# A change to a kernel

A Trainium2 kernel in Tile for eight cores. Each change is traced through the code before it is run; then its result is given, and at the end why.

## The reference

~~~python
import numpy as np
import jax
import jax.numpy as jnp
def _softmax(x, axis=-1):
    return jax.nn.softmax(x, axis=axis)
def _gelu(x):
    return jax.nn.gelu(x, approximate=True)
def _silu(x):
    return jax.nn.silu(x)
def _sigmoid(x):
    return jax.nn.sigmoid(x)
def _layernorm(x, axis=-1, eps=1e-05):
    m = jnp.mean(x, axis=axis, keepdims=True)
    v = jnp.var(x, axis=axis, keepdims=True)
    return (x - m) / jnp.sqrt(v + eps)
def _scatter_add(tgt, idx, src, axis=0):
    return tgt.at[idx].add(src)
def _segment_sum(src, seg, n):
    return jax.ops.segment_sum(src, seg, n)
kernel_name = 'mk_adaln_ffn_d1_seqx_r4_bf0c65'
def setup_float32(seed: int=0):
    np.random.seed(seed)
    _w = jnp.asarray
    def _rec_inputs():
        import jax
        import jax.numpy as jnp
        _rk = jax.random.key(0)
        x = -0.000125 + 0.9999 * jax.random.normal(jax.random.fold_in(_rk, 1), (32, 64, 1024), jnp.float32)
        _lenS = 64 - jax.random.randint(jax.random.fold_in(_rk, 7), (32,), 0, max(1, 64 // 4) + 1, jnp.int32)
        _lenS2 = 64 - jax.random.randint(jax.random.fold_in(_rk, 8), (32,), 0, max(1, 64 // 4) + 1, jnp.int32)
        cond_128 = 0.0061147 + 1.02565 * jax.random.normal(jax.random.fold_in(_rk, 11), (32, 128), jnp.float32)
        fside_S_0 = -0.022604 + 0.987366 * jax.random.normal(jax.random.fold_in(_rk, 12), (64,), jnp.float32)
        return (x, cond_128, fside_S_0)
    x, cond_128, fside_S_0 = _rec_inputs()
    def _L0_cond_setup():
        import jax, jax.numpy as jnp
        import numpy as np
        from jax import lax
        N, C_IN, L = (32, 64, 1024)
        C_OUT, K, GROUPS = (64, 9, 4)
        C_DIM, PAD, STRIDE = (128, 4, 1)
        key = jax.random.key(0)
        k1, k2, k3, k4, k5 = jax.random.split(key, 5)
        x = jax.random.normal(k1, (N, C_IN, L), dtype=jnp.float32)
        c = jax.random.normal(k2, (N, C_DIM), dtype=jnp.float32)
        weight = jax.random.normal(k3, (C_OUT, C_IN // GROUPS, K), dtype=jnp.float32)
        c_weight = jax.random.normal(k4, (C_OUT, C_DIM), dtype=jnp.float32)
        bias = jax.random.normal(k5, (C_OUT,), dtype=jnp.float32)
        return {'x': x, 'c': c, 'weight': weight, 'c_weight': c_weight, 'bias': bias}
    _L0_cond_all = _L0_cond_setup()
    _L0_cond_in = {k: v for k, v in _L0_cond_all.items() if k in ('weight', 'c_weight')}
    del _L0_cond_all
    def _L0_ffn_setup():
        import jax, jax.numpy as jnp
        import numpy as np
        IN_F = 1024
        OUT_F = 1024
        RANK = 8
        NUM_EXPERTS = 64
        TOP_K = 16
        ROUTER_DIM = 16
        ALPHA = 32
        SCALING = ALPHA / TOP_K
        BOTTLENECK = NUM_EXPERTS * RANK
        key = jax.random.key(0)
        ks = jax.random.split(key, 5)
        x = jax.random.normal(ks[0], (4, 1024, IN_F), dtype=jnp.float32)
        bound_a = float(np.sqrt(6.0 / IN_F))
        A_w = jax.random.uniform(ks[1], (BOTTLENECK, IN_F), jnp.float32, -bound_a, bound_a)
        B_w = jax.random.normal(ks[2], (OUT_F, BOTTLENECK), dtype=jnp.float32) * 0.02
        Wq_w = jax.random.normal(ks[3], (ROUTER_DIM, IN_F), dtype=jnp.float32) * 0.02
        keys = jax.random.normal(ks[4], (NUM_EXPERTS, ROUTER_DIM), dtype=jnp.float32) * 0.01
        return {'x': x, 'A_w': A_w, 'B_w': B_w, 'Wq_w': Wq_w, 'keys': keys}
    _L0_ffn_all = _L0_ffn_setup()
    _L0_ffn_in = {k: v for k, v in _L0_ffn_all.items() if k in ('A_w', 'B_w', 'Wq_w', 'keys')}
    del _L0_ffn_all
    return {'x': x, 'cond_128': cond_128, 'fside_S_0': fside_S_0, 'L0_cond_weight': _L0_cond_in['weight'], 'L0_cond_c_weight': _L0_cond_in['c_weight'], 'L0_ffn_A_w': _L0_ffn_in['A_w'], 'L0_ffn_B_w': _L0_ffn_in['B_w'], 'L0_ffn_Wq_w': _L0_ffn_in['Wq_w'], 'L0_ffn_keys': _L0_ffn_in['keys']}
def reference_float32(x, cond_128, fside_S_0, L0_cond_weight, L0_cond_c_weight, L0_ffn_A_w, L0_ffn_B_w, L0_ffn_Wq_w, L0_ffn_keys):
    import jax
    import jax.numpy as jnp
    def _L0_cond_ref(x, c, weight, c_weight, bias):
        import jax, jax.numpy as jnp
        import numpy as np
        from jax import lax
        N, C_IN, L = (32, 64, 1024)
        C_OUT, K, GROUPS = (64, 9, 4)
        C_DIM, PAD, STRIDE = (128, 4, 1)
        out = lax.conv_general_dilated(x, weight, window_strides=(STRIDE,), padding=[(PAD, PAD)], dimension_numbers=('NCH', 'OIH', 'NCH'), feature_group_count=GROUPS)
        ctx = jnp.einsum('nd,od->no', c, c_weight)
        out = out + ctx[:, :, None] + bias[None, :, None]
        return out
    def _L0_ffn_ref(x, A_w, B_w, Wq_w, keys):
        import jax, jax.numpy as jnp
        import numpy as np
        IN_F = 1024
        OUT_F = 1024
        RANK = 8
        NUM_EXPERTS = 64
        TOP_K = 16
        ROUTER_DIM = 16
        ALPHA = 32
        SCALING = ALPHA / TOP_K
        BOTTLENECK = NUM_EXPERTS * RANK
        q = jnp.einsum('bsd,rd->bsr', x, Wq_w)
        scores = jnp.einsum('bsr,er->bse', q, keys)
        top_vals, top_idx = jax.lax.top_k(scores, TOP_K)
        top_w = jax.nn.softmax(top_vals, axis=-1)
        gate = jnp.sum(jax.nn.one_hot(top_idx, NUM_EXPERTS, dtype=top_w.dtype) * top_w[..., None], axis=-2)
        z = jnp.einsum('bsd,nd->bsn', x, A_w)
        z = z.reshape(*z.shape[:-1], NUM_EXPERTS, RANK)
        z_gated = (z * gate[..., None]).reshape(*z.shape[:-2], BOTTLENECK)
        out = jnp.einsum('bsn,on->bso', z_gated, B_w) * SCALING
        return out
    x = x + _L0_ffn_ref(_L0_cond_ref(x, cond_128, L0_cond_weight, L0_cond_c_weight, fside_S_0), L0_ffn_A_w, L0_ffn_B_w, L0_ffn_Wq_w, L0_ffn_keys)
    return x
_drawn_inputs = setup_float32
def setup_float32(seed=0):
    import zlib
    import numpy as np
    out = dict(_drawn_inputs(seed))
    spreads = {}
    factors = {}
    for name, (base, spread) in spreads.items():
        noise = np.random.default_rng([zlib.crc32(name.encode()), seed]).standard_normal(out[name].shape)
        drawn = base * np.exp(spread * noise) if base else spread * noise
        out[name] = jnp.asarray(drawn.astype(out[name].dtype))
    for name, factor in factors.items():
        out[name] = (out[name] * factor).astype(out[name].dtype)
    return out
def setup_inputs():
    return {k: jnp.asarray(v).astype(jnp.bfloat16) for k, v in setup_float32(0).items()}
def reference(**inputs):
    out = reference_float32(**{k: v.astype(jnp.float32) for k, v in inputs.items()})
    return jax.tree.map(lambda v: v.astype(jnp.bfloat16), out)
~~~

## The kernel

This version passes the check below.

~~~python
import concourse.bass as bass
import concourse.tile as tile
from concourse import mybir
from concourse.libnrt import PhysicalAddress, logical_to_physical_core_id
from concourse.kernels.custom_comms.operand import get_peer_info
from concourse.masks import make_identity
BF = mybir.dt.bfloat16
F16 = mybir.dt.float16
F32 = mybir.dt.float32
ALU = mybir.AluOpType
ACTF = mybir.ActivationFunctionType
ET = mybir.EngineType
R = 8
NB = 4
L = 1024
HS = 2.0 ** -6
MS = 2.0 ** 8
XW = L + 8
NP = 4
N_WARM = 6
def input_shard_spec():
    ranks = ("core_a", "core_b", "hbm")
    return {"x": (ranks, None, None), "cond_128": (ranks, None)}
def kernel(tc, ins, outs):
    nc = tc.nc
    x, cond, bias = ins["x"], ins["cond_128"], ins["fside_S_0"]
    cw, ccw = ins["L0_cond_weight"], ins["L0_cond_c_weight"]
    A, B = ins["L0_ffn_A_w"], ins["L0_ffn_B_w"]
    Wq, keys = ins["L0_ffn_Wq_w"], ins["L0_ffn_keys"]
    out = outs[0]
    with (
        tc.sbuf_pool(name="consts", bufs=1) as cp,
        tc.sbuf_pool(name="work", bufs=2) as wp,
        tc.psum_pool(name="ps", bufs=1) as pp,
        tc.manual_schedule(engines={ET.PE, ET.SP, ET.Activation, ET.DVE}),
    ):
        xc = [cp.tile([128, 2, XW], BF, name=f"xc{i}") for i in range(2)]
        w_sb = cp.tile([64, 144], BF, name="w_sb")
        a_sb = cp.tile([128, 4, 1024], BF, name="a_sb")
        Av = A[:, :].rearrange("(p rr) d -> p rr d", rr=4)
        nc.sync.dma_start(a_sb[:, 0, :], Av[:, 0, :])
        nc.scalar.dma_start(w_sb[:], cw[:, :, :].rearrange("o c k -> o (c k)"))
        for xt in xc:
            nc.vector.memset(xt[:, :, 0:4], 0.0)
            nc.vector.memset(xt[:, :, L + 3:XW], 0.0)
        dummy = cp.tile([128, 512], BF, name="dummy")
        nc.vector.memset(dummy[:], 0.0)
        xv = x[:, :, :].rearrange("n c l -> c n l")
        def load_x(n0):
            for t in range(2):
                nc.sync.dma_start(xc[n0 // 2][t:128:2, :, 4 - t:4 - t + L], xv[:, n0:n0 + 2, :])
        b_sb = cp.tile([1, 64], BF, name="b_sb")
        cc_sb = cp.tile([68, 128], BF, name="cc_sb")
        keys_sb = cp.tile([64, 16], BF, name="keys_sb")
        wq_sb = cp.tile([16, 1024], BF, name="wq_sb")
        bw_sb = cp.tile([128, 8, 512], BF, name="bw_sb")
        xr = cp.tile([128, 2, 1024], BF, name="xr")
        Bv = B[:, :].rearrange("(ob p) n -> p ob n", p=128)
        xrv = x[:, :, :].rearrange("(t n) c l -> (n c) t l", t=2)
        def load_b(ob):
            nc.sync.dma_start(bw_sb[:, ob:ob + 2, :], Bv[:, ob:ob + 2, :])
        load_x(0)
        nc.scalar.dma_start(cc_sb[0:64, :], ccw[:, :])
        nc.sync.dma_start(a_sb[:, 1, :], Av[:, 1, :])
        nc.sync.dma_start(keys_sb[:], keys[:, :])
        nc.sync.dma_start(a_sb[:, 2, :], Av[:, 2, :])
        nc.sync.dma_start(wq_sb[:], Wq[:, :])
        nc.sync.dma_start(a_sb[:, 3, :], Av[:, 3, :])
        load_b(0)
        nc.sync.dma_start(xr[:, 0, :], xrv[:, 0, :])
        load_b(2)
        load_x(2)
        load_b(4)
        load_b(6)
        nc.sync.dma_start(xr[:, 1, :], xrv[:, 1, :])
        ident = cp.tile([128, 128], BF, name="ident")
        make_identity(nc, ident[:])
        nc.gpsimd.dma_start(cc_sb[64:68, :], cond[:, :])
        nc.gpsimd.dma_start(b_sb[:], bias[:].unsqueeze(0))
        ones = cp.tile([1, 128], BF, name="ones")
        nc.vector.memset(ones[:], 1.0)
        tiny = cp.tile([1, 1], F32, name="tiny")
        nc.scalar.activation(tiny[:], ones[:, 0:1], ACTF.Exp)
        w4 = cp.tile([64, 10, 16, 2], BF, name="w4")
        nc.vector.memset(w4[:, 0, :, 0], 0.0)
        nc.vector.memset(w4[:, 9, :, 1], 0.0)
        wv = w_sb[:].rearrange("o (c k) -> o k c", k=9)
        nc.vector.tensor_scalar_mul(w4[:, 1:10, :, 0], wv, HS)
        nc.vector.tensor_scalar_mul(w4[:, 0:9, :, 1], wv, HS)
        def warm(k, nm, tag):
            t = pp.tile([128, 512], F32, name=nm, tag=tag)
            for i in range(k):
                nc.tensor.matmul(t[:], lhsT=dummy[:, 0:128], rhs=dummy[:], start=True, stop=True)
        ht = cp.tile([128, 8, NB * 64], F16, name="ht")
        cb = cp.tile([128, NB, 64], F32, name="cb")
        def conv_tiles():
            return [pp.tile([128, 2, 8, 16], F32, name=f"cv{g}", tag=f"C{g}") for g in range(4)]
        def conv(ps, n0, n):
            for i, s in enumerate([2, 4, 0, 6, -2, 8, -4, 10]):
                q0, q1 = max(0, 2 - s), min(7, 11 - s)
                for g in range(4):
                    r = slice(g * 32, (g + 1) * 32)
                    nc.tensor.matmul(
                        ps[g][:, n, q0:q1 + 1, :].rearrange("m q o -> m (q o)"),
                        lhsT=xc[n0 // 2][r, n, s + 4:s + 5 + 8 * 127:8],
                        rhs=vr[r, s - 2 + q0:s - 1 + q1, :],
                        start=(i == 0), stop=(i == 7), skip_group_check=True,
                        tile_position=(g * 32, 0),
                    )
        def conv_evac(ps, n0, gs=range(4)):
            for g in gs:
                dst = ht[:, :, n0 * 64:(n0 + 2) * 64].rearrange("m q (n o) -> m n q o", n=2)
                c = cb[:, n0:n0 + 2, g * 16:(g + 1) * 16]
                nc.vector.tensor_tensor(
                    out=dst[:, :, :, g * 16:(g + 1) * 16], in0=ps[g][:],
                    in1=c.unsqueeze(2).to_broadcast([128, 2, 8, 16]), op=ALU.add,
                )
        at = [cp.tile([128, 8, 128], BF, name=f"at{r}") for r in range(4)]
        bt = [cp.tile([128, 4, 256], BF, name=f"bt{h}") for h in range(NP)]
        av = a_sb[:].rearrange("j r (m p) -> j r p m", p=8)
        bv = bw_sb[:].rearrange("o b (j r) -> o b r j", r=4)
        def tr_a(rr, tag):
            tp = pp.tile([128, 8, 128], BF, name="tp", tag=tag)
            for q in range(8):
                nc.tensor.transpose(tp[:, q, :], av[:, rr, 7 - q, :], ident[:])
            return tp
        def ev_a(rr, tp, eng):
            eng(at[rr][:], tp[:])
        def tr_b(ob, tag):
            tp = pp.tile([128, 4, 256], BF, name="tpb", tag=tag)
            for r in range(4):
                for i in range(2):
                    nc.tensor.transpose(
                        tp[:, r, i * 128:(i + 1) * 128], bv[:, ob + i, r, :], ident[:])
            return tp
        def ev_b(ob, tp, eng):
            eng(bt[ob // 2][:], tp[:])
        act, dve = nc.scalar.copy, nc.vector.tensor_copy
        zg = cp.tile([128, 4, NB * 64], BF, name="zg")
        y = cp.tile([128, 2, NP, 256], BF, name="y")
        ybuf = cp.tile([128, R - 1, 2, NP, 256], BF, name="ybuf")
        def scores(t):
            tok = slice(t * 128, (t + 1) * 128)
            sc = pp.tile([128, 64], F32, name="sc", tag="G")
            for q in range(8):
                nc.tensor.matmul(sc[:], lhsT=ht[:, q, tok], rhs=mt[:, q, :],
                                 start=(q == 0), stop=(q == 7))
            return sc
        class Router:
            def __init__(self, sc):
                self.sc = sc
                self.m1 = wp.tile([128, 8], F32, name="m1")
                nc.vector.max(self.m1[:], sc[:])
                self.nm = wp.tile([128, 1], F32, name="nm")
                self.s1 = wp.tile([128, 64], F32, name="s1")
                nc.vector.tensor_scalar_mul(self.nm[:], self.m1[:, 0:1], -1.0 / (HS * MS))
                nc.vector.match_replace(self.s1[:], self.m1[:], sc[:], -3.0e38)
            def exp(self):
                self.e1 = wp.tile([128, 64], F32, name="e1")
                nc.scalar.activation(self.e1[:], self.sc[:], ACTF.Exp, bias=self.nm[:],
                                     scale=1.0 / (HS * MS))
            def top(self):
                self.m2 = wp.tile([128, 8], F32, name="m2")
                nc.vector.max(self.m2[:], self.s1[:])
                self.s2 = wp.tile([128, 64], F32, name="s2")
                nc.vector.match_replace(self.s2[:], self.m2[:], self.s1[:], -3.0e38)
            def gates(self):
                self.g = wp.tile([128, 64, 2], BF, name="g")
                self.gs = wp.tile([128, 1], F32, name="gs")
                nc.vector.scalar_tensor_tensor(
                    out=self.g[:], in0=self.s2[:].unsqueeze(2).to_broadcast([128, 64, 2]),
                    scalar=-3.0e38, in1=self.e1[:].unsqueeze(2).to_broadcast([128, 64, 2]),
                    op0=ALU.is_le, op1=ALU.mult, accum_out=self.gs[:],
                )
            def recip(self):
                self.rs = wp.tile([128, 1], F32, name="rs")
                nc.vector.reciprocal(self.rs[:], self.gs[:])
        def ffn_in(t, zp, first, rrs):
            tok = slice(t * 128, (t + 1) * 128)
            for rr in rrs:
                for q in range(8):
                    nc.tensor.matmul(
                        zp[:, rr - first, :], lhsT=at[rr][:, q, :],
                        rhs=ht[:, q, tok], start=(q == 0), stop=(q == 7),
                    )
        def z_tile(k, tag):
            return pp.tile([128, k, 128], F32, name=f"zp{k}", tag=tag)
        def expand(r):
            gp = pp.tile([128, 128], F32, name="gp", tag="G")
            nc.tensor.matmul(gp[:], lhsT=r.g[:].rearrange("k e r -> k (e r)"), rhs=ident[:],
                             start=True, stop=True)
            r.gs2 = wp.tile([128, 128], F32, name="gs2")
            nc.scalar.mul(r.gs2[:], gp[:], 4.0 / HS)
        def gating(t, z, r, r0, k):
            tok = slice(t * 128, (t + 1) * 128)
            nc.vector.tensor_tensor(
                out=zg[:, r0:r0 + k, tok], in0=z[:],
                in1=r.gs2[:].unsqueeze(1).to_broadcast([128, k, 128]), op=ALU.mult,
            )
        def ffn_out(t, h, tag):
            tok = slice(t * 128, (t + 1) * 128)
            op = pp.tile([128, 256], F32, name="op", tag=tag)
            for nb in range(4):
                nc.tensor.matmul(
                    op[:], lhsT=zg[:, nb, tok], rhs=bt[h][:, nb, :],
                    start=(nb == 0), stop=(nb == 3),
                )
            return op
        def y_evac(t, h, op, r):
            nc.vector.scalar_tensor_tensor(
                out=y[:, t, h, :], in0=op[:], scalar=r.rs[:],
                in1=xr[:, t, h * 256:(h + 1) * 256], op0=ALU.mult, op1=ALU.add,
            )
        warm(N_WARM, "warm0", "G")
        a0 = tr_a(0, "T0")
        ev_a(0, a0, act)
        vr = cp.tile([128, 10, 16], BF, name="vr")
        vps = pp.tile([128, 10, 16], F32, name="vps", tag="T1")
        for j in range(10):
            for g in range(4):
                nc.tensor.matmul(
                    vps[g * 32:(g + 1) * 32, j, :],
                    lhsT=w4[:, j].rearrange("o c t -> o (c t)"),
                    rhs=ident[0:64, g * 16:(g + 1) * 16], start=True, stop=True,
                    skip_group_check=True, tile_position=(0, g * 32),
                )
        nc.vector.tensor_copy(vr[:], vps[:])
        ctp = pp.tile([128, 128], BF, name="ctp", tag="Z")
        nc.tensor.transpose(ctp[:, 0:68], cc_sb[:], ident[0:68, 0:68])
        ct = cp.tile([128, 68], BF, name="ct")
        nc.scalar.copy(ct[:], ctp[:, 0:68])
        warm(1, "warm1", "G")
        cv = conv_tiles()
        conv(cv, 0, 0)
        cbp = pp.tile([128, NB, 64], F32, name="cbp", tag="Z")
        nc.tensor.matmul(
            cbp[:], lhsT=ones[:], rhs=b_sb[:].unsqueeze(1).to_broadcast([1, NB, 64]),
            start=True, stop=False, skip_group_check=True,
        )
        for n in range(NB):
            nc.tensor.matmul(
                cbp[:, n, :], lhsT=ct[:, 64 + n:65 + n].to_broadcast([128, 128]),
                rhs=ct[:, 0:64], start=False, stop=(n == NB - 1), skip_group_check=True,
            )
        nc.scalar.mul(cb[:], cbp[:], HS)
        ktp = pp.tile([128, 128], BF, name="ktp", tag="G")
        nc.tensor.transpose(ktp[0:16, 0:64], keys_sb[:], ident[0:64, 0:64])
        kt = cp.tile([16, 64], BF, name="kt")
        nc.scalar.mul(kt[:], ktp[0:16, 0:64], MS)
        conv(cv, 0, 1)
        conv_evac(cv, 0)
        a1 = tr_a(1, "T1")
        mtp = pp.tile([128, 8, 64], F32, name="mtp", tag="G")
        wqv = wq_sb[:].rearrange("r (m p) -> r p m", p=8)
        for q in range(8):
            nc.tensor.matmul(mtp[:, q, :], lhsT=wqv[:, 7 - q, :], rhs=kt[:], start=True, stop=True)
        mt = cp.tile([128, 8, 64], F16, name="mt")
        nc.scalar.copy(mt[:], mtp[:])
        ev_a(1, a1, dve)
        a2 = tr_a(2, "T0")
        ev_a(2, a2, act)
        a3 = tr_a(3, "Z")
        r0 = Router(scores(0))
        r0.exp()
        ev_a(3, a3, act)
        r0.top()
        za = z_tile(3, "C3")
        ffn_in(0, za, 0, [0])
        r0.gates()
        r0.recip()
        b0 = tr_b(0, "T1")
        ev_b(0, b0, dve)
        ffn_in(0, za, 0, [1, 2])
        expand(r0)
        zb = z_tile(1, "T0")
        ffn_in(0, zb, 3, [3])
        gating(0, za, r0, 0, 3)
        gating(0, zb, r0, 3, 1)
        b1 = tr_b(2, "T1")
        ev_b(2, b1, act)
        op = ffn_out(0, 0, "Z")
        y_evac(0, 0, op, r0)
        cv = conv_tiles()
        conv(cv, 2, 0)
        op = ffn_out(0, 1, "T0")
        y_evac(0, 1, op, r0)
        conv(cv, 2, 1)
        conv_evac(cv, 2)
        b2 = tr_b(4, "T1")
        ev_b(4, b2, act)
        b3 = tr_b(6, "Z")
        ev_b(6, b3, act)
        op = ffn_out(0, 2, "T0")
        y_evac(0, 2, op, r0)
        r1 = Router(scores(1))
        r1.exp()
        r1.top()
        r1.gates()
        r1.recip()
        za = z_tile(3, "C0")
        ffn_in(1, za, 0, [0])
        op = ffn_out(0, 3, "T1")
        y_evac(0, 3, op, r0)
        ffn_in(1, za, 0, [1, 2])
        expand(r1)
        zb = z_tile(1, "C1")
        ffn_in(1, zb, 3, [3])
        gating(1, za, r1, 0, 3)
        gating(1, zb, r1, 3, 1)
        for h in range(NP):
            op = ffn_out(1, h, ["C2", "C3", "T0", "T1"][h])
            y_evac(1, h, op, r1)
        with tc.collective(
            replica_groups=[list(range(R))], shared_outs=[ybuf[:]], sems=4 * NP
        ) as cc:
            ov = out[:, :, :].rearrange(
                "(r t n) c (h l) -> t h (n c) r l", r=R, t=2, h=NP)
            for arm in tc.SwitchCoreId([ET.Pool, ET.SP], n=128):
                rank = arm.logical % R
                base = arm.logical - rank
                pas = [
                    PhysicalAddress.from_phys(
                        logical_to_physical_core_id(base + r, arm.node_id_4, trn_type="TRN2"),
                        node_id=arm.node_id_4)
                    for r in range(R)
                ]
                peers = [get_peer_info(pas[r], pas[0]) for r in range(R)]
                near = [r for r in range(1, R) if peers[r].peer_dma_mask == 0xFFFF]
                far = [r for r in range(1, R) if peers[r].peer_dma_mask != 0xFFFF]
                pieces = [(t, h) for t in range(2) for h in range(NP)]
                if rank:
                    peer = peers[rank]
                    for i, (t, h) in enumerate(pieces):
                        cc.remote_dma(
                            ybuf[:, rank - 1, t, h, :], y[:, t, h, :],
                            remote_sem=cc.sems[2 * i + (rank in far)],
                            pid=peer.peer_pid, routing_id=peer.peer_routing_id,
                            dma_engine_mask=peer.peer_dma_mask,
                        )
                else:
                    cc.wait_entry_barrier(synchronizes=[ybuf[:]])
                    def own(i):
                        t, h = pieces[i]
                        nc.sync.dma_start(ov[t, h, :, 0, :], y[:, t, h, :])
                    def theirs(i, k, grp):
                        t, h = pieces[i]
                        total = sum(bin(peers[r].peer_dma_mask).count("1") for r in grp)
                        cc.wait_inc(cc.sems[2 * i + k], total,
                                    acquire=[ybuf[:, r - 1, t, h, :] for r in grp])
                        lo = 0
                        for j in range(1, len(grp) + 1):
                            if j == len(grp) or grp[j] != grp[j - 1] + 1:
                                a, b = grp[lo], grp[j - 1] + 1
                                nc.sync.dma_start(ov[t, h, :, a:b, :], ybuf[:, a - 1:b - 1, t, h, :])
                                lo = j
                    for i in range(len(pieces)):
                        own(i)
                        theirs(i, 0, near)
                        if i:
                            theirs(i - 1, 1, far)
                    theirs(len(pieces) - 1, 1, far)
~~~

## The check

Each version is built for the chip and then run in the instruction-level simulator with its race detector on. The run must end, and the outputs must be finite and agree with the reference within bounds. A version can fail by a data race, a semaphore race, a deadlock, NaN or inf, wrong values, a read of memory that it has not written, or a refusal by the build. The simulator fills memory that was never written with NaN and refuses most reads of bytes that still belong to an earlier tile. Tile gives a tile its slot at its first write; tiles of one tag take their slots in the order in which the code first writes them, while other ready work may be reordered; a deadlock over slots is found when the kernel is built. The race detector takes semaphore waits and drains, with what follows from them, as order. Queue order serves between TensorE's matmuls and transposes, except in the row-tile case below; on another engine it does not order a compute instruction's write after an earlier compute instruction's read, whatever the distance. It also counts as data races, when nothing orders them, two engines on one PSUM bank and 32-partition quadrant, reads included; two matmuls from different row tiles of one tiling mode into one bank and quadrant; and two Pool instructions in which different Q7 cores both read or both write the same 16 partitions, the cores being counted from each operand's start partition. A wait on an engine's compute instruction covers its earlier compute instructions. Most reads of SBUF or PSUM bytes last written under another tensor's name are refused, padding included.

## Change 1, to the kernel above

~~~diff
--- before.py
+++ after.py
@@ -7,6 +7,7 @@
 BF = mybir.dt.bfloat16
 F16 = mybir.dt.float16
 F32 = mybir.dt.float32
+I32 = mybir.dt.int32
 ALU = mybir.AluOpType
 ACTF = mybir.ActivationFunctionType
 ET = mybir.EngineType
@@ -36,10 +37,9 @@
     ):
         xc = [cp.tile([128, 2, XW], BF, name=f"xc{i}") for i in range(2)]
         w_sb = cp.tile([64, 144], BF, name="w_sb")
-        a_sb = cp.tile([128, 4, 1024], BF, name="a_sb")
-        Av = A[:, :].rearrange("(p rr) d -> p rr d", rr=4)
-        nc.sync.dma_start(a_sb[:, 0, :], Av[:, 0, :])
-        nc.scalar.dma_start(w_sb[:], cw[:, :, :].rearrange("o c k -> o (c k)"))
+        a_sb = cp.tile([128, 16, 256], BF, name="a_sb")
+        Av = A[:, :].rearrange("(nb i) (k f) -> k i nb f", i=32, k=4)
+        nc.sync.dma_start(w_sb[:], cw[:, :, :].rearrange("o c k -> o (c k)"))
         for xt in xc:
             nc.vector.memset(xt[:, :, 0:4], 0.0)
             nc.vector.memset(xt[:, :, L + 3:XW], 0.0)
@@ -61,15 +61,14 @@
             nc.sync.dma_start(bw_sb[:, ob:ob + 2, :], Bv[:, ob:ob + 2, :])
         load_x(0)
         nc.scalar.dma_start(cc_sb[0:64, :], ccw[:, :])
-        nc.sync.dma_start(a_sb[:, 1, :], Av[:, 1, :])
-        nc.sync.dma_start(keys_sb[:], keys[:, :])
-        nc.sync.dma_start(a_sb[:, 2, :], Av[:, 2, :])
-        nc.sync.dma_start(wq_sb[:], Wq[:, :])
-        nc.sync.dma_start(a_sb[:, 3, :], Av[:, 3, :])
+        nc.scalar.dma_start(keys_sb[:], keys[:, :])
+        nc.scalar.dma_start(wq_sb[:], Wq[:, :])
+        for k in range(4):
+            nc.sync.dma_start(a_sb[32 * k:32 * k + 32, :, :], Av[k])
         load_b(0)
-        nc.sync.dma_start(xr[:, 0, :], xrv[:, 0, :])
         load_b(2)
         load_x(2)
+        nc.sync.dma_start(xr[:, 0, :], xrv[:, 0, :])
         load_b(4)
         load_b(6)
         nc.sync.dma_start(xr[:, 1, :], xrv[:, 1, :])
@@ -115,17 +114,13 @@
                     out=dst[:, :, :, g * 16:(g + 1) * 16], in0=ps[g][:],
                     in1=c.unsqueeze(2).to_broadcast([128, 2, 8, 16]), op=ALU.add,
                 )
-        at = [cp.tile([128, 8, 128], BF, name=f"at{r}") for r in range(4)]
+        at = [cp.tile([128, 512, 2], BF, name=f"at{u}") for u in range(4)]
         bt = [cp.tile([128, 4, 256], BF, name=f"bt{h}") for h in range(NP)]
-        av = a_sb[:].rearrange("j r (m p) -> j r p m", p=8)
         bv = bw_sb[:].rearrange("o b (j r) -> o b r j", r=4)
-        def tr_a(rr, tag):
-            tp = pp.tile([128, 8, 128], BF, name="tp", tag=tag)
-            for q in range(8):
-                nc.tensor.transpose(tp[:, q, :], av[:, rr, 7 - q, :], ident[:])
-            return tp
-        def ev_a(rr, tp, eng):
-            eng(at[rr][:], tp[:])
+        a32 = a_sb[:].rearrange("p nb f -> p (nb f)").bitcast(I32).rearrange(
+            "p (nb m u) -> p u nb m", nb=16, u=4)
+        def tr_a(u):
+            nc.vector.transpose(at[u][:].rearrange("m n e -> m (n e)").bitcast(I32), a32[:, u])
         def tr_b(ob, tag):
             tp = pp.tile([128, 4, 256], BF, name="tpb", tag=tag)
             for r in range(4):
@@ -175,16 +170,19 @@
             def recip(self):
                 self.rs = wp.tile([128, 1], F32, name="rs")
                 nc.vector.reciprocal(self.rs[:], self.gs[:])
-        def ffn_in(t, zp, first, rrs):
+        def z_tiles(tags):
+            return [pp.tile([128, 2, 128], F32, name=f"zp{i}", tag=tag) for i, tag in enumerate(tags)]
+        def ffn_in(t, zs, us):
             tok = slice(t * 128, (t + 1) * 128)
-            for rr in rrs:
-                for q in range(8):
-                    nc.tensor.matmul(
-                        zp[:, rr - first, :], lhsT=at[rr][:, q, :],
-                        rhs=ht[:, q, tok], start=(q == 0), stop=(q == 7),
-                    )
-        def z_tile(k, tag):
-            return pp.tile([128, k, 128], F32, name=f"zp{k}", tag=tag)
+            for u in us:
+                for i, z in enumerate(zs):
+                    for e in range(2):
+                        for r in range(2):
+                            nc.tensor.matmul(
+                                z[:, r, :], lhsT=at[u][:, 2 * i + r::4, e],
+                                rhs=ht[:, 7 - 2 * u - e, tok], start=(u == 0 and e == 0),
+                                stop=(u == 3 and e == 1), skip_group_check=True,
+                            )
         def expand(r):
             gp = pp.tile([128, 128], F32, name="gp", tag="G")
             nc.tensor.matmul(gp[:], lhsT=r.g[:].rearrange("k e r -> k (e r)"), rhs=ident[:],
@@ -212,8 +210,6 @@
                 in1=xr[:, t, h * 256:(h + 1) * 256], op0=ALU.mult, op1=ALU.add,
             )
         warm(N_WARM, "warm0", "G")
-        a0 = tr_a(0, "T0")
-        ev_a(0, a0, act)
         vr = cp.tile([128, 10, 16], BF, name="vr")
         vps = pp.tile([128, 10, 16], F32, name="vps", tag="T1")
         for j in range(10):
@@ -225,13 +221,18 @@
                     skip_group_check=True, tile_position=(0, g * 32),
                 )
         nc.vector.tensor_copy(vr[:], vps[:])
+        warm(2, "warm1", "G")
+        cv = conv_tiles()
+        conv(cv, 0, 0)
         ctp = pp.tile([128, 128], BF, name="ctp", tag="Z")
         nc.tensor.transpose(ctp[:, 0:68], cc_sb[:], ident[0:68, 0:68])
         ct = cp.tile([128, 68], BF, name="ct")
         nc.scalar.copy(ct[:], ctp[:, 0:68])
-        warm(1, "warm1", "G")
-        cv = conv_tiles()
-        conv(cv, 0, 0)
+        ktp = pp.tile([128, 128], BF, name="ktp", tag="G")
+        nc.tensor.transpose(ktp[0:16, 0:64], keys_sb[:], ident[0:64, 0:64])
+        kt = cp.tile([16, 64], BF, name="kt")
+        nc.scalar.mul(kt[:], ktp[0:16, 0:64], MS)
+        conv(cv, 0, 1)
         cbp = pp.tile([128, NB, 64], F32, name="cbp", tag="Z")
         nc.tensor.matmul(
             cbp[:], lhsT=ones[:], rhs=b_sb[:].unsqueeze(1).to_broadcast([1, NB, 64]),
@@ -243,41 +244,35 @@
                 rhs=ct[:, 0:64], start=False, stop=(n == NB - 1), skip_group_check=True,
             )
         nc.scalar.mul(cb[:], cbp[:], HS)
-        ktp = pp.tile([128, 128], BF, name="ktp", tag="G")
-        nc.tensor.transpose(ktp[0:16, 0:64], keys_sb[:], ident[0:64, 0:64])
-        kt = cp.tile([16, 64], BF, name="kt")
-        nc.scalar.mul(kt[:], ktp[0:16, 0:64], MS)
-        conv(cv, 0, 1)
         conv_evac(cv, 0)
-        a1 = tr_a(1, "T1")
         mtp = pp.tile([128, 8, 64], F32, name="mtp", tag="G")
         wqv = wq_sb[:].rearrange("r (m p) -> r p m", p=8)
         for q in range(8):
             nc.tensor.matmul(mtp[:, q, :], lhsT=wqv[:, 7 - q, :], rhs=kt[:], start=True, stop=True)
         mt = cp.tile([128, 8, 64], F16, name="mt")
         nc.scalar.copy(mt[:], mtp[:])
-        ev_a(1, a1, dve)
-        a2 = tr_a(2, "T0")
-        ev_a(2, a2, act)
-        a3 = tr_a(3, "Z")
+        warm(4, "warm2", "Z")
+        tr_a(0)
         r0 = Router(scores(0))
         r0.exp()
-        ev_a(3, a3, act)
+        tr_a(1)
+        za = z_tiles(["C2", "C3"])
+        ffn_in(0, za, [0])
+        b0 = tr_b(0, "T0")
+        ev_b(0, b0, act)
         r0.top()
-        za = z_tile(3, "C3")
-        ffn_in(0, za, 0, [0])
+        tr_a(2)
+        ffn_in(0, za, [1])
         r0.gates()
         r0.recip()
-        b0 = tr_b(0, "T1")
-        ev_b(0, b0, dve)
-        ffn_in(0, za, 0, [1, 2])
+        tr_a(3)
         expand(r0)
-        zb = z_tile(1, "T0")
-        ffn_in(0, zb, 3, [3])
-        gating(0, za, r0, 0, 3)
-        gating(0, zb, r0, 3, 1)
+        ffn_in(0, za, [2])
         b1 = tr_b(2, "T1")
         ev_b(2, b1, act)
+        ffn_in(0, za, [3])
+        gating(0, za[0], r0, 0, 2)
+        gating(0, za[1], r0, 2, 2)
         op = ffn_out(0, 0, "Z")
         y_evac(0, 0, op, r0)
         cv = conv_tiles()
@@ -290,23 +285,22 @@
         ev_b(4, b2, act)
         b3 = tr_b(6, "Z")
         ev_b(6, b3, act)
+        r1 = Router(scores(1))
+        r1.exp()
         op = ffn_out(0, 2, "T0")
         y_evac(0, 2, op, r0)
-        r1 = Router(scores(1))
-        r1.exp()
         r1.top()
         r1.gates()
         r1.recip()
-        za = z_tile(3, "C0")
-        ffn_in(1, za, 0, [0])
+        za = z_tiles(["C0", "C1"])
+        ffn_in(1, za, [0])
         op = ffn_out(0, 3, "T1")
         y_evac(0, 3, op, r0)
-        ffn_in(1, za, 0, [1, 2])
+        ffn_in(1, za, [1])
         expand(r1)
-        zb = z_tile(1, "C1")
-        ffn_in(1, zb, 3, [3])
-        gating(1, za, r1, 0, 3)
-        gating(1, zb, r1, 3, 1)
+        ffn_in(1, za, [2, 3])
+        gating(1, za[0], r1, 0, 2)
+        gating(1, za[1], r1, 2, 2)
         for h in range(NP):
             op = ffn_out(1, h, ["C2", "C3", "T0", "T1"][h])
             y_evac(1, h, op, r1)
~~~

### Trace

1. The hunks in order.
- `I32` is added as a dtype name.
- `a_sb` becomes `[128, 16, 256]` BF with the view `Av = "(nb i) (k f) -> k i nb f"`. The `w_sb` load moves to `nc.sync`.
- `keys_sb` and `wq_sb` move to `nc.scalar`, four loads fill `a_sb` by 32-partition blocks, and `xr[:, 0]` loads later.
- `at` becomes four `[128, 512, 2]` tiles. `tr_a` is now a VectorE transpose over an int32 view, without a PSUM tile.
- `ffn_in` loops u, tile, e, r into two `[128, 2, 128]` F32 PSUM tiles. `z_tile` becomes `z_tiles`.
- `a0` and its evacuation go. `warm1` has 2 trips, and `ctp`, `ktp` and `cbp` move around the convs.
- Batch 0: `warm2` on Z, `za` on C2/C3, `b0` on T0, `b1` on T1, and `tr_a(0..3)` between router steps.
- Batch 1: `za` on C0/C1. `r1` starts before `ffn_out(0, 2)`.

2. Loads. `A` is 512 x 1024, so nb=16, i=32, k=4, f=256. `Av[k]` has shape [32, 16, 256] and `a_sb[32 * k:32 * k + 32, :, :]` is the same shape. For k=0, 1, 3 the partitions are 0..31, 32..63, 96..127, so all 128 are written before any transpose. Partition 32k+i holds A[32nb+i, 256k+f]. Bytes per partition are 16*256*2 = 8192, as in the former 4*1024*2. `at` is 2048 bytes each before and after. No space question arises.

3. Is the transposed layout the one `ht` needs? The int32 view has 2048 words per partition, word nb*128 + 4m + u. `a32[:, u]` is [128, 16, 32], which is sixteen 32x32 blocks per quadrant. VectorE's transpose turns each block separately, so `at[u]` at partition 32k+m, word 32nb+i, receives the pair A[32nb+i, 256k + 8m + 2u + e]. With p = 32k+m, the feature is 8p + 2u + e. The old code took `av[:, rr, 7 - q, :]`, feature 8p + 7 - q, against `ht[:, q]`. The new `ht[:, 7 - 2 * u - e, tok]` gives the same feature: u=0,e=0 uses q=7, u=1,e=1 uses q=4, u=3,e=1 uses q=0. The address arithmetic closes.

4. Output columns. `at[u][:, 2 * i + r::4, e]` picks n = 4j + 2i + r, 128 columns, where the old `at[rr]` held row 4j + rr. So rr = 2i + r. `gating(0, za[0], r0, 0, 2)` and `gating(0, za[1], r0, 2, 2)` write `zg` slots 0,1 and 2,3. These match `bt`, unchanged.

5. Is the VectorE transpose itself legal? Source and destination are both SBUF int32, 512 elements per partition, start partition 0. The source is written as [128, 16, 32] and the destination as [128, 512]; the element counts agree. Whether the builder wants equal ranks, and whether the four-byte transpose carries bits unconverted, is not in the printed lines. The Trainium skill says only that VectorE transposes in 32x32 blocks, and that its arithmetic converts integers to fp32. This stays an open risk with no printed line to decide it.

6. PSUM slots, batch 0. C2 and C3 hold `cv` until `conv_evac(cv, 0)`, which DVE executes before `tr_a(0)`; `za` is first written after both. T0 has no earlier user now, since `a0` and `a2` are gone, so `b0` takes it free. T1 goes from `vps`, read by `tensor_copy(vr...)`, to `b1`. Z goes `ctp`, `cbp`, `warm2`, `op`; the first two are read by ScalarE copies. G goes `warm0`, `warm1`, `ktp`, `mtp`, `sc`, `gp`, each with its reader earlier than the next writer in code.

7. Can the engine orders form a cycle? DVE runs `conv_evac`, `tr_a(0)`, Router, `tr_a(1)`, `top`, `tr_a(2)`, `gates`, `recip`, `tr_a(3)`, gating. PE's `ffn_in(0, za, [0])` needs only `conv_evac` and `tr_a(0)`; `expand(r0)` needs `gates`, which needs `e1` from ScalarE, itself dependent on `scores(0)` earlier on PE. The last `ffn_in` needs `tr_a(3)`, which depends on the loads alone. ScalarE's `ev_b(0)` comes after `exp`, and PE writes `b0` before anything that waits on it. No cycle is found.

8. Batch 1. `za` on C0/C1 waits for `conv_evac(cv, 2)`. `Router(scores(1))` takes G after `gs2` is read from `gp`, and `wp` has two slots per tag for `r0` and `r1`. The earlier `r1.exp()` sits after `ev_b(6)` on ScalarE, with nothing that waits for it before. `ffn_out(0, 2, "T0")` follows `op` of h=1, read by `y_evac(0, 1, ...)`. This closes.

9. Accumulation in `ffn_in`. Each `z` is 2*128*4 = 1024 bytes, so r=0 and r=1 lie in one 2 KiB bank over all four quadrants. The matmuls for u=0, i=0 run in this order:
 - e=0, r=0: `start=(u == 0 and e == 0)` true, columns 0..127 are overwritten and their bits set.
 - e=0, r=1: start true again, columns 128..255.
 - e=1, r=0: start false.
 - e=1, r=1: start false.

Does the second start touch the first group's state? The PSUM page of the Trainium skill says a first matmul clears written-bits over the whole 2 KiB bank on the quadrants it writes, whichever bytes it writes, and that a later matmul without the flag overwrites where the bit is clear. So e=0, r=1 clears the bits of columns 0..127. Then e=1, r=0 finds them clear and overwrites the e=0 partial sum. The term with q=7 is lost for r=0. For r=1 the bits were set by its own start, and e=1 adds correctly.

10. Later trips. u=1 (q=5, then q=4) and u=3 (q=1, then q=0) have start false and add to set bits. r=0 therefore ends with seven of eight q terms, r=1 with eight. Tile i=1 repeats this in its own bank, losing rr=2. Thus A rows with rr=0 and rr=2, half of z, miss one eighth of the contraction, in batch 1 as well. The old `ffn_in` ran all q of one rr before the next rr's start, so its clears never hit an open sum. `skip_group_check=True` does not alter the bits.

11. Does another place in the code share this pattern harmlessly? `conv` finishes n=0 before the n=1 start, and `cbp` has one start over the whole bank with later matmuls false. `vps` and `mtp` accumulate nothing. Only the new loop interleaves two starts.

12. Size of the error. The conv output has spread about 16, z about 23, and gates near 1/16 over 128 active of 512 columns give an FFN term near 0.6 to 0.7 beside x of spread 1. Losing 1/8 of the variance in half of z gives an error of about 0.65 * sqrt(1/16), near 0.16. That is over a tenth of the output, far above bf16 rounding. All values stay finite.

13. Weighing. Data layout, slots, order and coverage close. The lost q=7 term in step 9 occurs on every schedule, because PE runs these matmuls in program order. The unresolved transpose operand form in step 5 could refuse the build first, but nothing printed shows it. The forecast is wrong values from the second start in a shared bank.

Verdict before the run: it gives wrong values (chance of passing: 6 in 100).

### Result

The version gave wrong values.

~~~text
AssertionError: relative error 1.437120e-01 > 2e-2
assert 0.14371199486698777 < 0.02
~~~

## Trying a fix

Step 9 found this fault: the start at e=0, r=1 clears the bits of r=0, so q=7 is lost. Step 12's 0.16 is near the message's 0.1437, against the bound 2e-2. The repair supplies one start per bank. Swapping loops e and r would leave two.

~~~diff
--- before.py
+++ after.py
@@ -181,5 +181,5 @@
                             nc.tensor.matmul(
                                 z[:, r, :], lhsT=at[u][:, 2 * i + r::4, e],
-                                rhs=ht[:, 7 - 2 * u - e, tok], start=(u == 0 and e == 0),
+                                rhs=ht[:, 7 - 2 * u - e, tok], start=(u == 0 and e == 0 and r == 0),
                                 stop=(u == 3 and e == 1), skip_group_check=True,
                             )
~~~

The matmul at u=0, e=0, r=0 clears the bank over all four quadrants. The first one at r=1 then finds clear bits in columns 128..255 and overwrites, so all eight q terms reach both halves in both batches. It relies on TensorE queue order, which holds within one row tile. No count or space changes. A layout fault hidden behind the first is possible, but the size of the error leaves it little room. Chance of passing: 94 in 100.

The patched version passed the check.

The run confirms that one start per bank, at u=0, e=0, r=0, brings the error within the bound; the patched version was not run on a chip. The patch cures the fault, adds no order and gives up neither an overlap nor a part of the change. The loop serves both tiles and both batches, and the code shows no other place to mend.

## Why change 1 failed

The rule comes from the PSUM page of the Trainium skill: a starting matmul clears the written-bits of the whole 2 KiB bank on the quadrants it writes, and one without start overwrites where the bit is clear. Before the change, each rr had finished its eight q terms when the next start came. A chip would be harmed: the page reports this overwrite measured on trn2, with no error raised.

The trace in hindsight. The forecast was right, by the real cause. Step 9 decided it.

Step 6 is false in "each with its reader earlier than the next writer": `warm0` and `warm1` have no reader.

Step 5 is false in "says only that VectorE transposes in 32x32 blocks": the Trainium skill also gives SBUF to SBUF and both dimensions divisible by 32. Its open doubt, carried into step 13, is settled for the check: the failing version built and ran, and the patched version passed with the int32 transpose unchanged.

The runs showed no second fault.

To carry over. When a matmul loop is reordered so that several accumulations stay open together, check that no two of them share a PSUM bank and quadrant while a later one still issues `start=True`; disjoint columns do not protect the earlier sum.
